# Graph network forward pass: edge aggregation, gated messages, normalised node updates

A Trainium2 kernel in raw Bass, and a series of changes to it. Each change is traced through the code, then its result is given.

The kernel works through nodes in pairs of groups: pair `k` is `j * 2 + q`, and `q` picks one of two buffers such as `nx[q]`, `nz[q]` and `nx1[q]`. For each pair SP loads `x`, a sum with `plain_h` goes into `nz[q]`, the vector engine takes statistics, the scalar engine applies scale and shift, and the tensor engine transposes and multiplies. `steps_h` covers pairs 0 to `STEPS - 1` while GpSimd gathers `x` rows, and the `step_a` loops cover the remaining pairs beside edge work; later phases b, c and d build edge rows, messages and scattered outputs. Counting semaphores order everything: `sN_x[q]` gains 32 per loaded pair, `sN["z1"]` one per sum and `sN["x1"]` two per normalised pair.

## The inputs

The reference program's inputs, by name, type and shape:

~~~text
x: float32 [50000, 128]
src: int32 [25000]
dst: int32 [25000]
edge_attr_64: float32 [25000, 64]
L0_gnn_W: float32 [128, 128]
L0_gnn_b: float32 [128]
L1_gnn_w1: float32 [320, 128]
L1_gnn_b1: float32 [128]
L1_gnn_w2: float32 [128, 128]
L1_gnn_b2: float32 [128]
L1_gnn_wg: float32 [320, 128]
L1_gnn_bg: float32 [128]
L1_gnn_wu: float32 [256, 128]
L1_gnn_bu: float32 [128]
~~~

## The kernel

This version passes the check below. Parts that the changes do not touch are left out, as marked.

~~~python
import numpy as np
import concourse.bass as bass
from concourse import mybir
from contextlib import ExitStack
F32, I32, F16, BF16 = mybir.dt.float32, mybir.dt.int32, mybir.dt.float16, mybir.dt.bfloat16
ALU, ACT = mybir.AluOpType, mybir.ActivationFunctionType
def gnn_kernel(nc, x, src, dst, edge_attr, W, b, w1, b1, w2, b2, wg, bg, wu, bu, out):
    P = 128
    N, D = x.shape
    E = src.shape[0]
    DE = edge_attr.shape[1]
    K = P - 2
    GT = 4
    T_REAL = -(-E // K)
    T = -(-T_REAL // (2 * GT)) * 2 * GT
    G = T // GT
    STEPS = G // 2
    R = 5
    RSTEPS = G // R
    assert RSTEPS * R == G
    SLOTS = T * P
    LAST_ROWS = E - (T_REAL - 1) * K
    NODE_GROUP = GT * P
    NG = -(-N // NODE_GROUP)
    NG_LAST_P = (N - (NG - 1) * NODE_GROUP) // GT
    PAIRS = NG // 2
    assert NG % 2 == 0 and 2 * STEPS == PAIRS + 1 and (N - (NG - 1) * NODE_GROUP) % GT == 0
    HI = -(-N // P)
    HC = -(-HI // P)
    NO_KEY = 65535.0
    SKIP = 70000.0
    FAR = 1.0e6
    EPS = 1e-5
    C1_TILES = T_REAL - P
    def dram(name, shape, dt):
        return nc.dram_tensor(name, shape, dt, kind="Internal").ap()
# ... lines 37 to 41 left out
    def slots_of(tab, g):
        return tab[bass.ds(g * (GT * P), GT * P), :].rearrange("(t s) d -> s t d", s=P)
    def nodes_of(tab, g, base=0, parts=P):
        return tab[bass.ds(g * NODE_GROUP + base, parts * GT), :].rearrange("(p j) d -> p (j d)", j=GT)
    ctx = ExitStack()
    with ctx:
        def sb(name, shape, dt=F32):
            return ctx.enter_context(nc.sbuf_tensor(name, shape, dt))
        def sem(name):
            return ctx.enter_context(nc.semaphore(name))
        bank = [ctx.enter_context(nc.psum_tensor(f"bank{i}", [P, 512], F32)) for i in range(8)]
# ... lines 53 to 76 left out
        QK, QS, QD, QB, QF, QL = range(6)
# ... lines 78 to 130 left out
        PT = 2 * GT
        ACT_TILES = 6
# ... lines 133 to 136 left out
            def __init__(self, name, n):
                self.st = sb(name + "_st", [P, n, 6])
                self.tmp = sb(name + "_tmp", [P, 4, n])
                self.mean, self.var, self.mhalf, self.rstd = (sb(name + t, [P, n]) for t in ("_mean", "_var", "_mhalf", "_rstd"))
# ... lines 141 to 150 left out
        AT = (0, 1, 0, 1, 2)
# ... lines 152 to 170 left out
        block = ctx.enter_context(nc.Block())
        def steps(eng, body, count=STEPS):
            body(0)
            with eng.Fori(1, count - 1) as s:
                body(s)
            body(count - 1)
        assert STEPS % 2 == 1 and PAIRS == 2 * STEPS - 1
        HALF = STEPS // 2
        def steps_h(eng, body):
            body(0, 0, 0)
            body(1, 0, 1)
            body(2, 1, 0)
            with eng.Fori(1, HALF) as i:
                body(i * 2 + 1, i, 1)
                body(i * 2 + 2, i + 1, 0)
        def turns_a(j, q):
            return j - HALF - (1 - q)
        def steps_a(eng, body, start=0):
            for s in range(start, 5):
                body(s, (s + STEPS) // 2, (s + STEPS) % 2)
            with eng.Fori(2, HALF - 1) as i:
                body(i * 2 + 1, i + HALF + 1, 0)
                body(i * 2 + 2, i + HALF + 1, 1)
            body(STEPS - 2, 2 * HALF, 0)
            body(STEPS - 1, 2 * HALF, 1)
        def first(s):
            return isinstance(s, int) and s == 0
        def before_pair(k, n):
            return isinstance(k, int) and k < n
        def free(eng, semaphore, g, back):
            if not (isinstance(g, int) and g < back):
                eng.wait_ge(semaphore, g - back + 1)
        def back3(u):
            return next(d for d in range(1, R + 1) if AT[(u - d) % R] == AT[u])
        class Chain:
            def __init__(self, eng, semaphore, share=0):
                self.eng, self.semaphore, self.share, self.base, self.used = eng, semaphore, share, 0, 0
            def begin(self, s):
                self.base, self.used = s * self.share, 0
            def link(self, ins, beside=None, n=0):
                self.used += 1
                ins.then_inc(self.semaphore, 1)
                if beside is not None:
                    beside(n)
                self.eng.wait_ge(self.semaphore, self.base + self.used)
            def end(self):
                assert self.used <= self.share, self.used
                if self.used < self.share:
                    self.eng.sem_inc(self.semaphore, self.share - self.used)
        def inv_sqrt(chain, y, v_, mhalf, tmp, beside=None, n=0):
            nc.vector.tensor_scalar(mhalf, v_, -0.5, None, ALU.mult)
            chain.link(nc.vector.tensor_scalar(y.bitcast(I32), v_.bitcast(I32), -0.5, float(0x5F3759DF), ALU.mult, ALU.add), beside, n)
            for i in range(3):
                chain.link(nc.vector.tensor_tensor(tmp, y, y, ALU.mult), beside, n + 3 * i + 1)
                chain.link(nc.vector.tensor_tensor(tmp, tmp, mhalf, ALU.mult), beside, n + 3 * i + 2)
                chain.link(nc.vector.scalar_tensor_tensor(y, tmp, 1.5, y, ALU.add, ALU.mult), beside, n + 3 * i + 3)
        @block.vector
        def _(v):
# ... lines 229 to 317 left out
            link(nc.vector.tensor_copy(bias_part[:, :, :], bias_in[:, :, :]))
            nc.vector.tensor_scalar(bias3[:, :, :], bias_part[:, :, :], third_m[:, 0:1], None, ALU.mult)
            link(nc.vector.tensor_tensor(bias_rest[:, :, :], bias_in[:, :, :], bias_part[:, :, :], ALU.subtract))
            for n in (1, 2):
                link(nc.vector.tensor_copy(bias_part[:, :, :], bias_rest[:, :, :]))
                for w in range(4):
                    nc.vector.scalar_tensor_tensor(bias3[:, w, :], bias_part[:, w, :], third_m[:, n:n + 1], bias3[:, w, :], ALU.mult, ALU.add)
                link(nc.vector.tensor_tensor(bias_rest[:, :, :], bias_rest[:, :, :], bias_part[:, :, :], ALU.subtract))
            v.wait_ge(s_wt, 1)
            link(nc.vector.tensor_copy(WT[:, :], bank[6][:, 0:P]))
            mark["weights"] = prep.used
            v.wait_ge(s_act0, 1)
            def sums(nm, lo, hi, beside=lambda i: None):
                tmp, st = nm.tmp, nm.st
                nc.vector.tensor_tensor(tmp[:, 0, lo:hi], st[:, lo:hi, 1], st[:, lo:hi, 4], ALU.add)
                nc.vector.tensor_tensor(tmp[:, 1, lo:hi], st[:, lo:hi, 1], st[:, lo:hi, 4], ALU.subtract)
                chain.link(nc.vector.tensor_tensor(tmp[:, 2, lo:hi], st[:, lo:hi, 2], st[:, lo:hi, 5], ALU.add), beside, 0)
                nc.vector.tensor_scalar(nm.mean[:, lo:hi], tmp[:, 0, lo:hi], 0.5, None, ALU.mult)
                chain.link(nc.vector.scalar_tensor_tensor(tmp[:, 3, lo:hi], tmp[:, 1, lo:hi], D / 4.0, tmp[:, 1, lo:hi], ALU.mult, ALU.mult), beside, 1)
                chain.link(nc.vector.tensor_tensor(tmp[:, 3, lo:hi], tmp[:, 3, lo:hi], tmp[:, 2, lo:hi], ALU.add), beside, 2)
                chain.link(nc.vector.tensor_scalar(nm.var[:, lo:hi], tmp[:, 3, lo:hi], 1.0 / D, EPS, ALU.mult, ALU.add), beside, 3)
                inv_sqrt(chain, nm.rstd[:, lo:hi], nm.var[:, lo:hi], nm.mhalf[:, lo:hi], tmp[:, 0, lo:hi], beside, 4)
            def stats(nm, at, z, n):
                for t in range(n):
                    ins = nc.vector.bn_stats(nm.st[:, at + t, :], z[:, t, :])
                return ins
            def normalize(nm, at, dest, z, n):
                for t in range(n):
                    ins = nc.vector.tensor_scalar(dest[:, t, :], z[:, t, :], nm.mean[:, at + t:at + t + 1],
                                                  nm.rstd[:, at + t:at + t + 1], ALU.subtract, ALU.mult)
                return ins
            def first_sum(j, q):
                k = j * 2 + q
                v.wait_ge(sN_x[q], 32 * (j + 1))
                if not before_pair(k, 2):
                    v.wait_ge(sN["x1"], 2 * (k - 1))
                nc.vector.tensor_tensor(nz[q], nx[q], plain_h[:, :].unsqueeze(1).to_broadcast([P, PT, D]),
                                        ALU.add).then_inc(sN["z1"], 1)
            def first_stat(k, q, t):
                if t == 0:
                    v.wait_ge(sN["z1"], k + 1)
                ins = nc.vector.bn_stats(norm_n.st[:, t, :], nz[q][:, t, :])
                if t == PT - 1:
                    ins.then_inc(sN["st1"], 1)
            def nodes(j, q, here=True, ahead=True, beside=lambda i: None, shared=False):
                k = j * 2 + q
                there = not before_pair(k, 2)
                if there:
                    v.wait_ge(sN["h"], 2 * (k - 1))
                    if not before_pair(k, 4):
                        v.wait_ge(sN["out"], k - 3)
                    if shared and not before_pair(k, STEPS + 2):
                        v.wait_ge(sN["out_v"], k - 1 - STEPS)
                    nc.vector.tensor_tensor(nz2[q], nx1[q], nh[q], ALU.add).then_inc(sN["z2"], 1)
                    v.wait_ge(sN["z2"], k - 1)
                    chain.link(stats(norm_n, PT, nz2[q], PT))
                if here:
                    v.wait_ge(sN["st1"], k + 1)
                lo, hi = 0 if here else PT, 2 * PT if there else PT
                if not before_pair(k, 2):
                    v.wait_ge(sN["x1"], 2 * (k - 1))
                if not before_pair(k, 4):
                    v.wait_ge(sN["out"], k - 3)
                if shared and not before_pair(k, STEPS + 1):
                    v.wait_ge(sN["out_v"], k - STEPS)
                def beside_sums(i):
                    if ahead:
                        if i == 3:
                            first_sum(j + q, 1 - q)
                        if 5 <= i < 5 + PT:
                            first_stat(k + 1, 1 - q, i - 5)
                    beside(i)
                norm_n.rstd = rstd_n[q]
                sums(norm_n, lo, hi, beside_sums)
                nc.vector.scalar_tensor_tensor(shift_n[q][:, lo:hi], norm_n.mean[:, lo:hi], -1.0, norm_n.rstd[:, lo:hi],
                                               ALU.mult, ALU.mult).then_inc(sN["norm"], 1)
                if shared:
                    v.wait_ge(sN_outst[q], 32 * (j - 1))
                    normalize(norm_n, PT + ACT_TILES, nout[q][:, ACT_TILES:PT, :], nz2[q][:, ACT_TILES:PT, :],
                              PT - ACT_TILES).then_inc(sN["out_v"], 1)
            for u in range(R):
                nc.vector.tensor_copy(ids_b[:, u, :], idx_dst[:, u * GT:(u + 1) * GT]).then_inc(sB["ids"], 1)
            def hot(s, u, t):
                g = s * 2 + u
                if t == 0 and not first(s):
                    v.wait_ge(s_hot_used, g - 1)
                at = g * GT + t
                nc.vector.tensor_scalar(hot_lo[:, u, t, :], iota_h[:, 0:P], lo_f[:, bass.ds(at, 1)], None, ALU.is_equal)
                ins = nc.vector.tensor_scalar(hot_hi[:, u, t, :], iota_h[:, :], hi_f[:, bass.ds(at, 1)], None, ALU.is_equal)
                if t == GT - 1:
                    ins.then_inc(s_hot, 1)
            chain = Chain(v, sem("s_chain_h"), share=16)
            def step_h(s, j, q):
                def beside(i):
                    if 1 <= i <= 2 * GT:
                        hot(s, (i - 1) // GT, (i - 1) % GT)
                chain.begin(s)
                nodes(j, q, True, True, beside)
                chain.end()
            first_sum(0, 0)
            for t in range(PT):
                first_stat(0, 0, t)
            steps_h(v, step_h)
            chain = Chain(v, sem("s_chain_a"), share=18)
            def edge_weights(s, turn_, q):
                for u in range(2):
                    g = s * 2 + u
                    slot = 2 * q + u
                    v.wait_ge(sA_tab[slot], 64 * (turn_ + 1))
                    free(v, sA["part"], g, 4)
                    nc.vector.tensor_copy(idx_x1[:, bass.ds(g * GT, GT)], tabs[:, slot, :, 1])
                    nc.vector.tensor_tensor(weight0[0:K, bass.ds(g * GT, GT)], tabs[0:K, slot, :, 0],
                                            rdst[0:K, bass.ds(g * GT, GT)], ALU.mult).then_inc(sA["w"], 1)
                for u in range(2):
                    g = s * 2 + u
                    v.wait_ge(sA["w"], g + 1)
                    nc.vector.tensor_tensor(flw[:, 2 * q + u, :, :], firstlast[:, bass.ds(g * GT, GT), :],
                                            weight0[:, bass.ds(g * GT, GT)].unsqueeze(2).to_broadcast([P, GT, 2]),
                                            ALU.mult).then_inc(sA["flw"], 1)
            def step_a(s, j, q):
                chain.begin(s)
                end = isinstance(s, int)
                nodes(j, q, not (end and s == STEPS - 1), not (end and s >= STEPS - 2), shared=True)
                if not (end and s < 2):
                    edge_weights(s - 2, turns_a(j, q) - 1, q)
                chain.end()
            step_a(0, HALF, 1)
            v.wait_ge(s_pe0, 4)
            link(nc.vector.tensor_copy(tab[:, 0, :], bank[7][:, 0:HI]))
            mark["counts"] = prep.used
            nc.vector.tensor_scalar(tab[:, 4, :], tab[:, 0, :], 1.0, None, ALU.max)
            link(nc.vector.tensor_scalar(tab[:, 7, :], node_i[:, :], float(SLOTS), None, ALU.add))
            inv_sqrt(prep, tab[:, 5, :], tab[:, 4, :], tab[:, 8, :], tab[:, 6, :])
            v.wait_ge(s_pe0, 5)
            link(nc.vector.tensor_copy(tab[:, 1, :], bank[6][:, 0:HI]))
            link(nc.vector.tensor_tensor_scan(tab[:, 2, :], ones[:, 0:HI], tab[:, 1, :], 0.0, ALU.mult, ALU.add))
            link(nc.vector.tensor_tensor(tab[:, 3, :], tab[:, 2, :], tab[:, 1, :], ALU.subtract))
            link(nc.vector.tensor_tensor(tab[:, 3, :], tab[:, 3, :], bank[5][:, 0:HI], ALU.add))
            link(nc.vector.tensor_scalar(tab_i[:, :], tab[:, 3, :], 0.5 - K / 2, 1.0 / K, ALU.add, ALU.mult))
            link(nc.vector.tensor_copy(tab[:, 6, :], tab_i[:, :]))
            link(nc.vector.scalar_tensor_tensor(tab[:, 3, :], tab[:, 6, :], float(P - K), tab[:, 3, :], ALU.mult, ALU.add))
            link(nc.vector.tensor_tensor(tab[:, 6, :], tab[:, 3, :], tab[:, 7, :], ALU.subtract))
            link(nc.vector.scalar_tensor_tensor(tab[:, 6, :], tab[:, 0, :], 0.0, tab[:, 6, :], ALU.is_gt, ALU.mult))
            link(nc.vector.tensor_tensor(tab[:, 6, :], tab[:, 6, :], tab[:, 7, :], ALU.add))
            mark["tab"] = prep.used
            v.wait_ge(s_pe0, 6)
# ... lines 464 to 484 left out
            def take_ids_b(s, u):
                nc.vector.tensor_copy(ids_b[:, u, :], idx_dst[:, bass.ds((s * R + u) * GT, GT)]).then_inc(sB["ids"], 1)
            def take_ids_d(s, u):
                nc.vector.tensor_copy(ids_d[:, u, :], idx_out[:, bass.ds((s * R + u) * GT, GT)]).then_inc(sD["ids"], 1)
            def edge_layer(begin, early, late, after_residual, before_norm, keys, S, weights, xd, h, z, dest, sem_of, s_key, s_xd, xd_count, s_st, st_count, s_done):
                def residual(s, u):
                    g = s * R + u
                    v.wait_ge(s_xd[u], xd_count * (s + 1))
                    v.wait_ge(sem_of["h"], g + 1)
                    free(v, s_done, g, R)
                    nc.vector.tensor_tensor(z[:, u, :, :], xd[:, u, :, :], h[:, u, :, :], ALU.add).then_inc(sem_of["z"], 1)
                    after_residual(s, u)
                def statistics(s, u):
                    v.wait_ge(sem_of["z"], s * R + u + 1)
                    return stats(norm_e, u * GT, z[:, u, :, :], GT)
                def norms(s, u, count):
                    for w in range(u, u + count):
                        if not (isinstance(s, int) and s == 0):
                            v.wait_ge(s_st[w], st_count * s)
                        before_norm(s, w)
                        normalize(norm_e, w * GT, dest[:, w, :, :], z[:, w, :, :], GT).then_inc(s_done, 1)
                def step(s, batches=((0, R),), ahead=True):
                    chain.begin(s)
                    behind = not first(s)
# ... lines 509 to 548 left out
            def next_ids_b(s, u):
                if not (isinstance(s, int) and s == RSTEPS - 1):
                    take_ids_b(s + 1, u)
            edge_layer(False, ((0, R),), ((0, 3), (3, R - 3)), next_ids_b, lambda s, u: None, *layer_b)
            def product_c(g, u, n):
                v.wait_ge(sC["M"], g + 1)
                if n is not None:
                    v.wait_ge(sC_st[u], 16 * n)
                nc.vector.tensor_tensor(cm[:, u, :, :], bank[5][:, :].rearrange("p (t d) -> p t d", t=GT),
                                        bias_in[:, B_B2, :].unsqueeze(1).to_broadcast([P, GT, D]), ALU.add).then_inc(sC["mb"], 1)
                v.wait_ge(sC["mb"], g + 1)
                v.wait_ge(sC["g"], g + 1)
                nc.vector.scalar_tensor_tensor(cm[:, u, :, :], cg[:, u, :, :], 1.0, cm[:, u, :, :], ALU.add, ALU.mult).then_inc(sC["m"], 1)
            def step_c(s):
                for u in range(2):
# ... lines 564 to 588 left out
        def _(act):
            def turn():
                act.sem_inc(s_act_turn, 1)
            act.wait_ge(s_load, 16 * 16)
            nc.scalar.activation(plain_h[:, :], bias_in[:, B_B, :], ACT.Tanh).then_inc(s_act0, 1)
            def keep_part(g, u, s_part, s_partev, b0):
                act.wait_ge(s_part, g + 1)
                turn()
                nc.scalar.activation(part[:, :, bass.ds(g * GT, GT)].rearrange("p a t -> p t a"),
                                     bank[b0 + u][:, 0:2 * GT].rearrange("p (t a) -> p t a", a=2), ACT.Copy).then_inc(s_partev, 1)
            def nodes(j, q, here=True, shared=False):
                k = j * 2 + q
                act.wait_ge(sN["norm"], k + 1)
                if here:
                    if not before_pair(k, 2):
                        act.wait_ge(sN_x1st[q], 32 * j)
                    turn()
                    for t in range(PT):
                        ins = nc.scalar.activation(nx1[q][:, t, :], nz[q][:, t, :], ACT.Identity, bias=shift_n[q][:, t:t + 1],
                                                   scale=rstd_n[q][:, t:t + 1])
                        if t % GT == GT - 1:
                            ins.then_inc(sN["x1"], 1)
                def keep_turned(w):
                    act.wait_ge(sN["T"], 2 * k + w + 1)
                    if not before_pair(k, 2):
                        act.wait_ge(sN["O"], 2 * k + w - 3)
                    nc.scalar.activation(nx1T[q][:, w, :], bank[w][:, :], ACT.Copy).then_inc(sN["Tev"], 1)
                def second_norm(lo, hi):
                    for t in range(lo, hi):
                        ins = nc.scalar.activation(nout[q][:, t, :], nz2[q][:, t, :], ACT.Identity,
                                                   bias=shift_n[q][:, PT + t:PT + t + 1], scale=rstd_n[q][:, PT + t:PT + t + 1])
                    return ins
                there = not before_pair(k, 2)
                if here:
                    keep_turned(0)
                if there:
                    if not before_pair(k, 4):
                        act.wait_ge(sN_outst[q], 32 * (j - 1))
                    turn()
                    second_norm(0, GT)
                if here:
                    keep_turned(1)
                if there:
                    second_norm(GT, ACT_TILES if shared else PT).then_inc(sN["out"], 1)
                if here:
                    if there:
                        act.wait_ge(sN["z2"], k - 1)
                    for w in range(2):
                        act.wait_ge(sN["O"], 2 * k + w + 1)
                        nc.scalar.activation(nh[q][:, w * GT:(w + 1) * GT, :].rearrange("p t d -> p (t d)"), bank[2 + w][:, :],
                                             ACT.Silu).then_inc(sN["h"], 1)
            steps_h(act, lambda s, j, q: nodes(j, q))
            def step_a(s, j, q):
                nodes(j, q, not (isinstance(s, int) and s == STEPS - 1), True)
                for u in range(2):
                    if not (isinstance(s, int) and s < 3):
                        keep_part(s * 2 - 6 + u, u, sA["part"], sA["partev"], 4)
# ... lines 646 to 649 left out
            def tanh_b(g, u):
                act.wait_ge(sB["O"], g + 1)
                free(act, sB["z"], g, R)
                nc.scalar.activation(bh[:, u, :, :].rearrange("p t d -> p (t d)"), bank[3 + AT[u]][:, :], ACT.Tanh).then_inc(sB["h"], 1)
# ... lines 654 to 695 left out
            def silu_d(g, u):
                act.wait_ge(sD["O"], g + 1)
                free(act, sD["z"], g, R)
                nc.scalar.activation(dh[:, u, :, :].rearrange("p t d -> p (t d)"), bank[6 + u % 2][:, :], ACT.Silu).then_inc(sD["h"], 1)
# ... lines 700 to 715 left out
        def _(pe):
            mm = nc.tensor.matmul
            def transpose(dest, src_, parts=P):
                return nc.tensor.transpose(dest, src_, ident[0:parts, 0:parts])
# ... lines 720 to 729 left out
            for a in range(2):
                for c in range(2):
                    transpose(bank[2][:, 2 * a + c:2 * a + c + 1], line_ex[0:1, a, c * P:(c + 1) * P], 1)
            mm(bank[3][:, :], ones[0:1, 0:P], line[0:1, 2:4, :].rearrange("o a b -> o (a b)"), start=True, stop=True).then_inc(s_pe0, 1)
            pe.wait_ge(s_chain, mark["rows"])
            for n in range(6):
# ... lines 736 to 740 left out
            def bias_mm(dest, n):
                return mm(dest, onesb[:, :], bias3[:, n, :].unsqueeze(1).to_broadcast([P, GT, D]), start=True, stop=False)
            def tile_at(t):
                return slice(t * P, (t + 1) * P)
            def nodes(j, q):
                k = j * 2 + q
                for w in range(2):
                    pe.wait_ge(sN["x1"], 2 * k + w + 1)
                    if not before_pair(k, 1):
                        pe.wait_ge(sN["Tev"], 2 * k + w - 1)
                    for t in range(GT):
                        ins = transpose(bank[w][:, tile_at(t)], nx1[q][:, w * GT + t, :])
                    ins.then_inc(sN["T"], 1)
                for w in range(2):
                    pe.wait_ge(sN["Tev"], 2 * k + w + 1)
                    if not before_pair(k, 1):
                        pe.wait_ge(sN["h"], 2 * k + w - 1)
                    bias_mm(bank[2 + w][:, :], B_BU)
                    for t in range(GT):
                        ins = mm(bank[2 + w][:, tile_at(t)], nx1T[q][:, w, tile_at(t)], wux[:, :], start=False, stop=t == GT - 1)
                    ins.then_inc(sN["O"], 1)
            def step_h(s, j, q):
                for u in range(2):
                    pe.wait_ge(s_hot, s * 2 + u + 1)
                    for t in range(GT):
                        ins = mm(bank[7][:, 0:HI], hot_lo[0:K, u, t, :], hot_hi[0:K, u, t, :], start=False, stop=False)
                    ins.then_inc(s_hot_used, 1)
                nodes(j, q)
            steps_h(pe, step_h)
            mm(bank[7][:, 0:HI], zerosb[:, 0:P], zerosb[:, 0:HI], start=False, stop=True).then_inc(s_pe0, 1)
            pe.wait_ge(s_chain, mark["counts"])
            mm(bank[5][:, 0:HI], before[:, :], tab[:, 0, :], start=True, stop=True)
            mm(bank[6][:, 0:HI], ones[:, 0:P], tab[:, 0, :], start=True, stop=True).then_inc(s_pe0, 1)
            pe.wait_ge(s_chain, mark["tab"])
            for c in range(HC):
# ... lines 776 to 780 left out
            def parts_a(s, turn_, q):
                for u in range(2):
# ... lines 783 to 790 left out
                    ins.then_inc(sA["part"], 1)
            def step_a(s, j, q):
                if not (isinstance(s, int) and s < 3):
                    parts_a(s - 3, turns_a(j, 1 - q) - (1 if q else 2), 1 - q)
                if not (isinstance(s, int) and s == STEPS - 1):
                    nodes(j, q)
# ... lines 797 to 800 left out
            def carry_mm(s_cpe):
                pe.wait_ge(s_cpe, 1)
                for a in range(2):
                    for c in range(2):
                        ins = transpose(bank[6][:, (2 * a + c) * P:(2 * a + c + 1) * P], carry[:, a, c * P:(c + 1) * P])
                ins.then_inc(s_cpe, 1)
# ... lines 807 to 857 left out
            def messages_c(g, u):
# ... lines 859 to 864 left out
                mm(bank[3][:, :], w1d[:, :], cdT[:, u, :], start=False, stop=False)
                mm(bank[3][:, :], w1e[:, :], ceT[0:DE, u, :], start=False, stop=True).then_inc(sC["H"], 1)
                if later:
                    pe.wait_ge(sC["g"], g)
# ... lines 869 to 880 left out
            def step_c(s):
                for u in range(2):
                    g = s * 2 + u
                    transposes_c(s, u)
                    if not (first(s) and u == 0):
                        messages_c(g - 1, 1 - u)
# ... lines 887 to 927 left out
        def _(sp):
# ... lines 929 to 935 left out
            with nc.allow_non_contiguous_dma(reason="one key per tile"):
                pairs = ((prev_i[1:P, 0:1], K - 1, P - 1), (prev_i[0:C1_TILES, 1:2], P * K - 1, C1_TILES),
                         (next_i[:, 0:1], K, P), (next_i[0:C1_TILES - 1, 1:2], (P + 1) * K, C1_TILES - 1))
                for tile, at, n in pairs:
                    sp.dma_start(tile, dst[at:at + (n - 1) * K + 1].unsqueeze(1)[::K, :]).then_inc(s_idx_ld, 16)
            sp.wait_ge(s_prefill, 2)
            for tile, ap in ((Wsb[:, :], W), (w1s[:, :], w1[0:D, :]), (w1d[:, :], w1[D:2 * D, :]), (w1e[:, :], w1[2 * D:, :]),
# ... lines 943 to 946 left out
            for n, ap in ((B_B, b), (B_B2, b2), (B_BG, bg), (B_BU, bu)):
                sp.dma_start(bias_in[:, n, :], ap.unsqueeze(0).to_broadcast([P, D])).then_inc(s_load, 16)
            sp.wait_ge(s_chain, mark["keys"])
            sp.dma_start(key_rows[0:P, :], rows[:, QK, 0, :]).then_inc(s_keys, 16)
            sp.dma_start(key_rows[P:T, :], rows[0:T - P, QK, 1, :]).then_inc(s_keys, 16)
            def load_nodes(j, q):
                for w in range(2):
                    g = (j * 2 + q) * 2 + w
                    parts = NG_LAST_P if isinstance(g, int) and g == NG - 1 else P
                    sp.dma_start(nx[q][0:parts, w * GT:(w + 1) * GT, :].rearrange("p j d -> p (j d)"),
                                 nodes_of(x, g, 0, parts)).then_inc(sN_x[q], 16)
            def store_nodes(j, q, tile, table, base, s_done, groups=(0, 1)):
                for w in groups:
                    g = (j * 2 + q) * 2 + w
                    parts = NG_LAST_P if isinstance(g, int) and g == NG - 1 else P
                    sp.dma_start(nodes_of(table, g, base, parts),
                                 tile[0:parts, w * GT:(w + 1) * GT, :].rearrange("p j d -> p (j d)")).then_inc(s_done, 16)
            def nodes(j, q, here=True, ahead=True, shared=False):
                k = j * 2 + q
                if ahead:
                    sp.wait_ge(sN["z1"], k + 1)
                    load_nodes(j + 1, q)
                if here:
                    sp.wait_ge(sN["x1"], 2 * (k + 1))
                    store_nodes(j, q, nx1[q], x1_tab, SLOTS, sN_x1st[q])
                if not before_pair(k, 2):
                    sp.wait_ge(sN["out"], k - 1)
                    store_nodes(j - 1, q, nout[q], out, 0, sN_outst[q], (0,))
                    if shared:
                        sp.wait_ge(sN["out_v"], k + 1 - STEPS)
                    store_nodes(j - 1, q, nout[q], out, 0, sN_outst[q], (1,))
            load_nodes(0, 0)
            load_nodes(0, 1)
            def step_h(s, j, q):
                for u in range(2):
                    slot = 2 * q + u
                    sp.wait_ge(sH_xs[slot], 64 * (j + 1))
                    sp.dma_start(slots_of(src_feat, s * 2 + u), xs[:, slot, :, :]).then_inc(sH_st[slot], 16)
                nodes(j, q)
            steps_h(sp, step_h)
            sp.wait_ge(s_chain, mark["tabout"])
            full = HC - 1
            sp.dma_start(node_tab[0:full * P * P, :].rearrange("(c p l) w -> p c (l w)", p=P, l=P),
                         tab_out[:, 0:full, :, :].rearrange("p c l w -> p c (l w)")).then_inc(s_tab, 16)
            sp.dma_start(node_tab[full * P * P:HI * P, :].rearrange("(p l) w -> p (l w)", l=P),
                         tab_out[0:HI - full * P, full, :, :].rearrange("p l w -> p (l w)")).then_inc(s_tab, 16)
            for q in range(2):
                for u in range(2):
                    sp.wait_ge(sH_st[2 * q + u], 16 * (HALF + 1 - q))
            def load_a(s, u, slot):
                free(sp, sA["part"], s * 2 + u, 4)
                sp.dma_start(axs[:, slot, :, :], slots_of(src_feat, s * 2 + u)).then_inc(sA_xs[slot], 16)
            def step_a(s, j, q):
                end = isinstance(s, int)
                if not (end and s < 1):
                    for u in range(2):
                        load_a(s - 1, u, 2 * (1 - q) + u)
                nodes(j, q, not (end and s == STEPS - 1), not (end and s >= STEPS - 3), True)
            for s in range(3):
                step_a(s, (s + STEPS) // 2, (s + STEPS) % 2)
            with sp.Fori(1, HALF - 2) as i:
                step_a(i * 2 + 1, i + HALF + 1, 0)
                step_a(i * 2 + 2, i + HALF + 1, 1)
            for s in range(STEPS - 4, STEPS):
                step_a(s, (s + STEPS) // 2, (s + STEPS) % 2)
            nodes(STEPS, 0, False, False, True)
            for u in range(2):
                load_a(STEPS - 1, u, 2 + u)
            def load_keys_b(s, u):
                g = s * R + u
                free(sp, sB["S"], g, R)
                sp.dma_start(bkey[:, u, :], key_rows[bass.ds(g * GT, GT), :].rearrange("t s -> (t s)").unsqueeze(0)
                             .to_broadcast([P, GT * P])).then_inc(sB_key[u], 16)
            sp.wait_ge(s_keys, 32)
            for u in range(R):
                load_keys_b(0, u)
            sp.wait_ge(s_carry0, 1)
            for side in range(2):
                for c, n in ((0, P), (1, T - P)):
                    sp.dma_start(src_feat.rearrange("(t s) d -> t s d", s=P)[c * P:c * P + n, K + side, :],
                                 carry_rows[0:n, side, c, :]).then_inc(s_cst0, 16)
            sp.wait_ge(s_cst0, 64)
            def load_b(s, u):
                g = s * R + u
                if not first(s):
                    load_keys_b(s, u)
                free(sp, sB["A"], g, R)
                sp.dma_start(bxs[:, u, :, :], slots_of(src_feat, g)).then_inc(sB_xs[u], 16)
            def store_b(s, u):
                g = s * R + u
                sp.wait_ge(sB["x1"], g + 1)
                sp.dma_start(slots_of(x1_tab, g), bx1[:, u, :, :]).then_inc(sB_st[u], 16)
            def step_b(s):
                if not (isinstance(s, int) and s == RSTEPS - 1):
                    for u in range(R):
                        load_b(s + 1, u)
                if not first(s):
                    for u in range(R):
                        store_b(s - 1, u)
# ... lines 1046 to 1066 left out
            def store_c(g, u):
                sp.wait_ge(sC["m"], g + 1)
                sp.dma_start(slots_of(messages, g), cm[:, u, :, :]).then_inc(sC_st[u], 16)
            def step_c(s):
                for u in range(2):
                    if not (isinstance(s, int) and s == STEPS - 1):
                        load_c(s + 1, u)
                    if not (first(s) and u == 0):
                        store_c(s * 2 + u - 1, 1 - u)
            for u in range(2):
                load_c(0, u)
            def load_keys_d(s, u):
                g = s * R + u
                free(sp, sD["S"], g, R)
                sp.dma_start(dkey[:, u, :], key_rows[bass.ds(g * GT, GT), :].rearrange("t s -> (t s)").unsqueeze(0)
                             .to_broadcast([P, GT * P])).then_inc(sD_key[u], 16)
            def load_residual_d(s, u):
                g = s * R + u
                free(sp, sD["z"], g, R)
                sp.dma_start(dxd[:, u, :, :], slots_of(x1_tab, g)).then_inc(sD_xd[u], 16)
# ... lines 1087 to 1103 left out
            def load_d(s, u):
                g = s * R + u
                if not first(s):
                    load_keys_d(s, u)
                free(sp, sD["A"], g, R)
                sp.dma_start(dms[:, u, :, :], slots_of(messages, g)).then_inc(sD_ms[u], 16)
            for u in range(R):
                load_d(0, u)
            def step_d(s):
                for u in range(R):
                    load_d(s + 1, u)
                for u in range(R):
                    load_residual_d(s + 1, u)
            step_d(0)
            with sp.Fori(1, RSTEPS - 1) as s:
                step_d(s)
            for u in range(R):
                sp.wait_ge(sD_st[u], 64 * RSTEPS)
        @block.gpsimd
        def _(pool):
            nc.gpsimd.iota(iota_i[:, :], pattern=[[1, HI]], base=0, channel_multiplier=0)
            nc.gpsimd.iota(node_i[:, :], pattern=[[P, HI]], base=0, channel_multiplier=1)
            nc.gpsimd.iota(edge_i[:, :, :], pattern=[[P * K, 2], [1, K]], base=0, channel_multiplier=K)
            nc.gpsimd.memset(ones[:, :], 1.0).then_inc(s_mask0, 1)
            pool.wait_ge(s_mask0, 1)
            nc.gpsimd.affine_select(out=ident[:, :], in_=ones[:, 0:P], pattern=[[-1, P]], compare_op=ALU.is_equal,
                                    fill=0.0, base=0, channel_multiplier=1)
            nc.gpsimd.affine_select(out=third_m[:, :], in_=ones[:, 0:3], pattern=[[-1, 3]], compare_op=ALU.is_equal,
                                    fill=0.0, base=0, channel_multiplier=1)
            nc.gpsimd.affine_select(out=before[:, :], in_=ones[:, 0:P], pattern=[[1, P]], compare_op=ALU.is_gt,
                                    fill=0.0, base=0, channel_multiplier=-1).then_inc(s_consts, 1)
            def turn():
                pool.sem_inc(s_pool_turn, 1)
            def take_ids(ids, idx, s, u, s_ids, slot=None):
                g = s * 2 + u
                nc.gpsimd.tensor_copy(ids[:, u if slot is None else slot, :], idx[:, bass.ds(g * GT, GT)]).then_inc(s_ids, 1)
                pool.wait_ge(s_ids, g + 1)
                turn()
            def gather(dest, table, ids, u, t, s_done):
                nc.gpsimd.indirect_dma_start(dest, None, table, bass.IndirectOffsetOnAxis(ap=ids[:, u, t:t + 1], axis=0)
                                             ).then_inc(s_done, 16)
            pool.wait_ge(s_chain, mark["deg"])
            def step_h(s, j, q):
                for u in range(2):
                    slot = 2 * q + u
                    if not before_pair(s, 2):
                        pool.wait_ge(sH_st[slot], 16 * j)
                        turn()
                    take_ids(ids_h, idx_src, s, u, s_hids, slot)
                    for t in range(GT):
                        gather(xs[:, slot, t, :], x[:, :], ids_h, slot, t, sH_xs[slot])
            steps_h(pool, step_h)
            pool.wait_ge(s_tab, 32)
            def step_a(s, j, q):
                for u in range(2):
                    slot = 2 * q + u
                    if not before_pair(s, 2):
                        pool.wait_ge(sA["flw"], s * 2 + u - 3)
                        turn()
                    take_ids(ids_a, idx_src, s, u, sA["ids"], slot)
                    for t in range(GT):
                        gather(tabs[:, slot, t, :], node_tab[:, :], ids_a, slot, t, sA_tab[slot])
            steps_a(pool, step_a)
            for q in range(2):
                for u in range(2):
                    pool.wait_ge(sH_st[2 * q + u], 16 * (HALF + 1 - q))
            def step_b(s):
                for u in range(R):
                    if not first(s):
                        pool.wait_ge(sB["z"], s * R + u - R + 1)
                        turn()
                    pool.wait_ge(sB["ids"], s * R + u + 1)
                    turn()
                    for t in range(GT):
                        gather(bxd[:, u, t, :], x[:, :], ids_b, u, t, sB_xd[u])
            steps(pool, step_b, RSTEPS)
            for u in range(R):
                pool.wait_ge(sB_st[u], 16 * RSTEPS)
            for q in range(2):
                pool.wait_ge(sN_x1st[q], 32 * (STEPS - q))
            def step_c(s):
                for u in range(2):
                    if not first(s):
                        pool.wait_ge(sC["T"], s * 2 + u - 1)
                        turn()
                    take_ids(ids_c, idx_x1, s, u, sC["ids"])
                    for t in range(GT):
                        gather(cxs[:, u, t, :], x1_tab[:, :], ids_c, u, t, sC_xs[u])
            steps(pool, step_c)
            for q in range(2):
                pool.wait_ge(sN_outst[q], 32 * (STEPS - q))
            def step_d(s):
                for u in range(R):
                    pool.wait_ge(sD["ids"], s * R + u + 1)
                    turn()
                    pool.wait_ge(sD["out"], s * R + u + 1)
                    turn()
                    for t in range(GT):
                        nc.gpsimd.indirect_dma_start(out[:, :], bass.IndirectOffsetOnAxis(ap=ids_d[:, u, t:t + 1], axis=0),
                                                     dout[:, u, t, :], None, bounds_check=N - 1, oob_is_err=False
                                                     ).then_inc(sD_st[u], 16)
            steps(pool, step_d, RSTEPS)
_INS = ["x", "src", "dst", "edge_attr_64", "L0_gnn_W", "L0_gnn_b", "L1_gnn_w1", "L1_gnn_b1", "L1_gnn_w2", "L1_gnn_b2",
        "L1_gnn_wg", "L1_gnn_bg", "L1_gnn_wu", "L1_gnn_bu"]
def kernel(**inputs):
# ... lines 1209 to 1212 left out
    for name in _INS:
        a = np.ascontiguousarray(inputs[name])
        arrays[f"in_{name}_dram"] = a
        args.append(nc.dram_tensor(f"in_{name}_dram", a.shape, mybir.dt.from_np(a.dtype), kind="ExternalInput").ap())
    shape = inputs["x"].shape
    args.append(nc.dram_tensor("out_dram", shape, F32, kind="ExternalOutput").ap())
# ... lines 1219 to 1222 left out
~~~

## The check

Each version is built for the chip and then run in the instruction-level simulator with its race detector on. The run must end, and the outputs must be finite and agree with the reference within bounds. A version can fail by a data race (a PSUM bank conflict among them), a semaphore race, a deadlock, NaN or inf, wrong values, a read of memory that it has not written, or a refusal by the build. The simulator fills memory that was never written with NaN and refuses most reads of bytes that still belong to an earlier tile.

## Change 1, to the kernel above

~~~diff
--- before.py
+++ after.py
@@ -359,7 +359,7 @@
                 ins = nc.vector.bn_stats(norm_n.st[:, t, :], nz[q][:, t, :])
                 if t == PT - 1:
                     ins.then_inc(sN["st1"], 1)
-            def nodes(j, q, here=True, ahead=True, beside=lambda i: None, shared=False):
+            def nodes(j, q, here=True, ahead=True, beside=lambda i: None, shared=False, adds=True):
                 k = j * 2 + q
                 there = not before_pair(k, 2)
                 if there:
@@ -382,7 +382,7 @@
                     v.wait_ge(sN["out_v"], k - STEPS)
                 def beside_sums(i):
                     if ahead:
-                        if i == 3:
+                        if i == 3 and adds:
                             first_sum(j + q, 1 - q)
                         if 5 <= i < 5 + PT:
                             first_stat(k + 1, 1 - q, i - 5)
@@ -412,7 +412,7 @@
                     if 1 <= i <= 2 * GT:
                         hot(s, (i - 1) // GT, (i - 1) % GT)
                 chain.begin(s)
-                nodes(j, q, True, True, beside)
+                nodes(j, q, True, True, beside, adds=False)
                 chain.end()
             first_sum(0, 0)
             for t in range(PT):
@@ -1002,13 +1002,15 @@
                     for u in range(2):
                         load_a(s - 1, u, 2 * (1 - q) + u)
                 nodes(j, q, not (end and s == STEPS - 1), not (end and s >= STEPS - 3), True)
-            for s in range(3):
-                step_a(s, (s + STEPS) // 2, (s + STEPS) % 2)
+            body = step_a
+            body(0, HALF, 1)
+            body(1, HALF + 1, 0)
+            body(2, HALF + 1, 1)
             with sp.Fori(1, HALF - 2) as i:
-                step_a(i * 2 + 1, i + HALF + 1, 0)
-                step_a(i * 2 + 2, i + HALF + 1, 1)
+                body(i * 2 + 1, i + HALF + 1, 0)
+                body(i * 2 + 2, i + HALF + 1, 1)
             for s in range(STEPS - 4, STEPS):
-                step_a(s, (s + STEPS) // 2, (s + STEPS) % 2)
+                body(s, (s + STEPS) // 2, (s + STEPS) % 2)
             nodes(STEPS, 0, False, False, True)
             for u in range(2):
                 load_a(STEPS - 1, u, 2 + u)
@@ -1142,6 +1144,8 @@
             def gather(dest, table, ids, u, t, s_done):
                 nc.gpsimd.indirect_dma_start(dest, None, table, bass.IndirectOffsetOnAxis(ap=ids[:, u, t:t + 1], axis=0)
                                              ).then_inc(s_done, 16)
+            pool.wait_ge(s_act0, 1)
+            turn()
             pool.wait_ge(s_chain, mark["deg"])
             def step_h(s, j, q):
                 for u in range(2):
@@ -1152,6 +1156,13 @@
                     take_ids(ids_h, idx_src, s, u, s_hids, slot)
                     for t in range(GT):
                         gather(xs[:, slot, t, :], x[:, :], ids_h, slot, t, sH_xs[slot])
+                    if u == 0:
+                        pool.wait_ge(sN_x[1 - q], 32 * (j + q + 1))
+                        if not before_pair(s, 1):
+                            pool.wait_ge(sN["x1"], 2 * s)
+                        turn()
+                        nc.gpsimd.tensor_tensor(nz[1 - q], nx[1 - q], plain_h[:, :].unsqueeze(1).to_broadcast([P, PT, D]),
+                                                ALU.add).then_inc(sN["z1"], 1)
             steps_h(pool, step_h)
             pool.wait_ge(s_tab, 32)
             def step_a(s, j, q):
~~~

The change moves the `nz` sums of `step_h` from the vector engine to GpSimd, keeps `first_sum(0, 0)` on the vector engine, and unrolls three `step_a` calls of the SP queue. Two things are to be checked: whether each SP `body` call receives the turn and parity its step had, and whether every threshold waited for on `sN["z1"]` implies that the sum of that very pair is complete.

`STEPS` is `2 * HALF + 1`. For steps 0, 1 and 2, `(s + STEPS) // 2` gives `HALF`, `HALF + 1`, `HALF + 1`, and `(s + STEPS) % 2` gives 1, 0, 1. The three `body` calls carry exactly these values, so the first place holds.

`sN["z1"]` now has two producers. `first_sum(0, 0)` raises it on the vector engine for pair 0. GpSimd raises it for pair 1 in step 0, where `sN_x[1]` at 32 is the one node count it waits for, since `if not before_pair(s, 1):` skips the `x1` wait. Neither sum waits for the other, so a count of 1 may belong to pair 1.

SP's `nodes(0, 0)` waits for that count of 1, then `load_nodes(1, 0)` overwrites `nx[0]`. `first_sum(0, 0)` waits only for `sN_x[0]` at 32, the first load, so its read of `nx[0]` is unordered against the refill: a data race. `first_stat(0, 0, 0)` also passes on pair 1's count, but it stands behind `first_sum(0, 0)` in the vector queue, so the refill is met first.

Verdict: it fails with a data race.

Result: the version failed with a data race.

~~~text
RaceCondition: Single-core race (core 0)
READ(room) without proper synchronization with prior op WRITE(room) that updates n_x_0 to 48, but this READ only waited on n_x_0 >= 32. The prior op is SDMA packets on HWDGE queue of SP (qSPDynamicHW) engines 0,1,2,3,4,5,6,7,8,9,10,11,12,13,14,15 (#34 on engine 0).
Prior Instruction I-6060 :  SP DMACopy wait:S[n_z1]>=1 out=[dt.float32@room_set+2048:[[19456, 128], [1, 512]]] in=[dt.float32@in_x_dram_set+262144:[[512, 128], [1, 512]]] queue=qSPDynamicHW mode=Copy oob_is_err=True cce_op=AluOpType.bypass single_packet=False ant_dge_precooked=True  update:S[n_x_0]+=16
[cut]
~~~

## Change 2, to the kernel above

~~~diff
--- before.py
+++ after.py
@@ -359,7 +359,7 @@
                 ins = nc.vector.bn_stats(norm_n.st[:, t, :], nz[q][:, t, :])
                 if t == PT - 1:
                     ins.then_inc(sN["st1"], 1)
-            def nodes(j, q, here=True, ahead=True, beside=lambda i: None, shared=False):
+            def nodes(j, q, here=True, ahead=True, beside=lambda i: None, shared=False, adds=True):
                 k = j * 2 + q
                 there = not before_pair(k, 2)
                 if there:
@@ -382,7 +382,7 @@
                     v.wait_ge(sN["out_v"], k - STEPS)
                 def beside_sums(i):
                     if ahead:
-                        if i == 3:
+                        if i == 3 and adds:
                             first_sum(j + q, 1 - q)
                         if 5 <= i < 5 + PT:
                             first_stat(k + 1, 1 - q, i - 5)
@@ -412,9 +412,8 @@
                     if 1 <= i <= 2 * GT:
                         hot(s, (i - 1) // GT, (i - 1) % GT)
                 chain.begin(s)
-                nodes(j, q, True, True, beside)
+                nodes(j, q, True, True, beside, adds=False)
                 chain.end()
-            first_sum(0, 0)
             for t in range(PT):
                 first_stat(0, 0, t)
             steps_h(v, step_h)
@@ -1142,7 +1141,13 @@
             def gather(dest, table, ids, u, t, s_done):
                 nc.gpsimd.indirect_dma_start(dest, None, table, bass.IndirectOffsetOnAxis(ap=ids[:, u, t:t + 1], axis=0)
                                              ).then_inc(s_done, 16)
+            pool.wait_ge(s_act0, 1)
+            turn()
             pool.wait_ge(s_chain, mark["deg"])
+            pool.wait_ge(sN_x[0], 32)
+            turn()
+            nc.gpsimd.tensor_tensor(nz[0], nx[0], plain_h[:, :].unsqueeze(1).to_broadcast([P, PT, D]),
+                                    ALU.add).then_inc(sN["z1"], 1)
             def step_h(s, j, q):
                 for u in range(2):
                     slot = 2 * q + u
@@ -1152,6 +1157,13 @@
                     take_ids(ids_h, idx_src, s, u, s_hids, slot)
                     for t in range(GT):
                         gather(xs[:, slot, t, :], x[:, :], ids_h, slot, t, sH_xs[slot])
+                    if u == 0:
+                        pool.wait_ge(sN_x[1 - q], 32 * (j + q + 1))
+                        if not before_pair(s, 1):
+                            pool.wait_ge(sN["x1"], 2 * s)
+                        turn()
+                        nc.gpsimd.tensor_tensor(nz[1 - q], nx[1 - q], plain_h[:, :].unsqueeze(1).to_broadcast([P, PT, D]),
+                                                ALU.add).then_inc(sN["z1"], 1)
             steps_h(pool, step_h)
             pool.wait_ge(s_tab, 32)
             def step_a(s, j, q):
~~~

The change moves all `nz` sums of `step_h`, the one for pair 0 included, from the vector engine to GpSimd. Two things are to be checked: whether `sN["z1"]` counts the pairs in order across the handover to the vector engine in `step_a`, and whether the GpSimd waits on `sN_x` and `sN["x1"]` guard `nx` and `nz` without a cycle among the queues.

GpSimd sums pair 0 before `steps_h`, then pair `s + 1` in each step, which makes `STEPS + 1` increments of `sN["z1"]`. The Trainium skill's GPSIMD page has each core take its instructions in turn and an instruction complete when all eight are done, so the count follows pair order. With `adds=False` the vector engine adds none in `step_h`. Its last `step_h` waits in `first_stat` for `STEPS + 1`, and only afterwards does `step_a` sum pair `STEPS + 1`. The count stays in order.

GpSimd reads `nx[1 - q]` behind `32 * (j + q + 1)`, two DMAs of 16 per pair; SP refills it only after that pair's `sN["z1"]`. It overwrites `nz[1 - q]` behind `sN["x1"]` at `2 * s`: the scalar engine has finished pair `s - 1`, and its `norm` wait stands behind that pair's statistics. `s_act0` covers `plain_h`.

GpSimd step `s` needs vector and scalar work of step `s - 1` and SP's load from step `s - 1`. Those need GpSimd sums and gathers of step `s - 1` or earlier, so no circle closes. The wait for `mark["deg"]` ahead of pair 0's sum closes none either: the vector queue reaches the mark before `first_stat(0, 0, 0)`.

Verdict: it passes the check.

Result: the version passed the check.

## Change 3, on top of change 2

~~~diff
--- before.py
+++ after.py
@@ -382,7 +382,7 @@
                     v.wait_ge(sN["out_v"], k - STEPS)
                 def beside_sums(i):
                     if ahead:
-                        if i == 3 and adds:
+                        if i == 3:
                             first_sum(j + q, 1 - q)
                         if 5 <= i < 5 + PT:
                             first_stat(k + 1, 1 - q, i - 5)
@@ -1001,13 +1001,15 @@
                     for u in range(2):
                         load_a(s - 1, u, 2 * (1 - q) + u)
                 nodes(j, q, not (end and s == STEPS - 1), not (end and s >= STEPS - 3), True)
-            for s in range(3):
-                step_a(s, (s + STEPS) // 2, (s + STEPS) % 2)
+            body = step_a
+            body(0, HALF, 1)
+            body(1, HALF + 1, 0)
+            body(2, HALF + 1, 1)
             with sp.Fori(1, HALF - 2) as i:
-                step_a(i * 2 + 1, i + HALF + 1, 0)
-                step_a(i * 2 + 2, i + HALF + 1, 1)
+                body(i * 2 + 1, i + HALF + 1, 0)
+                body(i * 2 + 2, i + HALF + 1, 1)
             for s in range(STEPS - 4, STEPS):
-                step_a(s, (s + STEPS) // 2, (s + STEPS) % 2)
+                body(s, (s + STEPS) // 2, (s + STEPS) % 2)
             nodes(STEPS, 0, False, False, True)
             for u in range(2):
                 load_a(STEPS - 1, u, 2 + u)
~~~

The change drops the `adds` test in `beside_sums`, so `first_sum` again depends on `ahead` alone, and writes out three SP `step_a` calls through the name `body`. Two things are to be checked: whether each pair in `step_h` gets one sum into `nz` and one increment of `sN["z1"]`, and whether the `body` calls carry the arguments that the former loop computed.

In the version it starts from, GpSimd writes every sum up to pair `STEPS`: pair 0 before `steps_h`, pair `s + 1` within step `s`. `step_h` calls the vector engine's `nodes` with `ahead` true, and `if i == 3:` no longer reads `adds`. In step 0 the vector engine therefore calls `first_sum(0, 1)` for pair 1, which GpSimd also sums into `nz[1]`.

For `k` = 1 that call skips the `x1` wait and waits only for `sN_x[1]` at 32, the same threshold GpSimd uses. The vector queue's last word from GpSimd is `first_stat(0, 0, 0)`, `sN["z1"]` at 1, which is pair 0's sum. Nothing orders the two writes of `nz[1]`: a data race. Pair 1 also counts twice, which spoils SP's test before it refills `nx[1]`; but that refill is in SP's step 1, behind `sN["x1"]` at 2, which needs a `norm` increment issued after `first_sum(0, 1)`. The double write is met first.

The `body` arguments, `HALF` with 1, `HALF + 1` with 0 and `HALF + 1` with 1, match `STEPS` = `2 * HALF + 1`.

Verdict: it fails with a data race.

Result: the version failed with a data race.

~~~text
RaceCondition: Single-core race (core 0)
WRITE(room) without proper synchronization with prior op WRITE(room) which is Pool instruction #19, but this WRITE is only synchronized with Pool instructions through #13.
Prior Instruction I-7126 :  PL TensorTensor out=[dt.float32@room_set+5120:[[19456, 128], [1, 1024]]] in=[dt.float32@room_set+3072:[[19456, 128], [1, 1024]], dt.float32@plain_h_set:[[128, 128], [0, 8], [1, 128]]] op=AluOpType.add  update:S[n_z1]++1
Current Instruction I-231 : DVE TensorTensor wait:S[n_x_1]>=32 out=[dt.float32@room_set+5120:[[19456, 128], [1, 1024]]] in=[dt.float32@room_set+3072:[[19456, 128], [1, 1024]], dt.float32@plain_h_set:[[128, 128], [0, 8], [1, 128]]] op=AluOpType.add  update:S[n_z1]++1
~~~
